# A change to a kernel

A Trainium2 kernel in Tile for eight cores. Each change is traced through the code before it is run; then its result is given, and at the end why.

## The inputs

From the reference program:

~~~python
kernel_name = 'mk_conv_preact_d2_conv_nchw1024_ae31a1'
~~~

The reference program's inputs, by name, type and shape, before any split over the cores:

~~~text
x: bfloat16 [128, 1024, 14, 14]
L1_conv_w1: bfloat16 [256, 1024, 1, 1]
L1_conv_w2: bfloat16 [256, 256, 3, 3]
L1_conv_w3: bfloat16 [1024, 256, 1, 1]
L1_conv_g1: bfloat16 [256]
L1_conv_b1: bfloat16 [256]
L1_conv_m1: bfloat16 [256]
L1_conv_v1: bfloat16 [256]
L1_conv_g2: bfloat16 [256]
L1_conv_b2: bfloat16 [256]
L1_conv_m2: bfloat16 [256]
L1_conv_v2: bfloat16 [256]
L1_conv_g3: bfloat16 [1024]
L1_conv_b3: bfloat16 [1024]
L1_conv_m3: bfloat16 [1024]
L1_conv_v3: bfloat16 [1024]
~~~

## The kernel

This version passes the check below.

~~~python
import concourse.tile as tile
from concourse import mybir, bass
from concourse.libnrt import (PhysicalAddress, get_dma_mask_from_physical,
                              logical_to_physical_core_id)
from concourse.masks import make_identity
POOL = mybir.EngineType.Pool
GROUPS = [list(range(8))]
BF, F32 = mybir.dt.bfloat16, mybir.dt.float32
ACT = mybir.ActivationFunctionType
ALU = mybir.AluOpType
S = 196
F = 8 * S
EPS = 1e-5
N_ROOT = 2
N_PEER = (128 - N_ROOT) // 7
REST = N_PEER - N_ROOT
SLOTS = 5
NEAR, FAR = (1, 2, 3), (4, 5, 6, 7)
def input_shard_spec():
    return {}
def route(arm):
    rank = arm.logical % 8
    me = int(arm) % 128
    root = logical_to_physical_core_id(arm.logical - rank, arm.node_id_4)
    pa = PhysicalAddress.from_phys(root, node_id=arm.node_id_4)
    mask = 0 if rank == 0 else get_dma_mask_from_physical(me, root)
    return rank, mask, {"pid": pa.pnc, "routing_id": pa.rid}
def leaves(arm):
    me = int(arm) % 128
    to = []
    for r in range(1, 8):
        phys = logical_to_physical_core_id(arm.logical + r, arm.node_id_4)
        pa = PhysicalAddress.from_phys(phys, node_id=arm.node_id_4)
        mask = get_dma_mask_from_physical(me, phys)
        to.append((mask & -mask, {"pid": pa.pnc, "routing_id": pa.rid}))
    return to
def image_of(rank, n):
    return N_ROOT * rank + n if n < N_ROOT else REST * rank + 8 * N_ROOT - REST - N_ROOT + n
def kernel(tc, ins, outs):
    nc = tc.nc
    v, act, pe = nc.vector, nc.scalar, nc.tensor
    xv = ins["x"].rearrange("n (p k) h w -> n p (k h w)", k=8)
    ov = outs[0].rearrange("n (p k) h w -> n p (k h w)", k=8)
    w1, w2, w3 = (ins[f"L1_conv_w{i}"] for i in (1, 2, 3))
    from contextlib import ExitStack
    with ExitStack() as es:
        const = es.enter_context(tc.sbuf_pool(name="const", bufs=1))
        work = es.enter_context(tc.sbuf_pool(name="work", bufs=2))
        small = es.enter_context(tc.sbuf_pool(name="small", bufs=3))
        psum = es.enter_context(tc.psum_pool(name="psum", bufs=2))
        pid = nc.sync.partition_id()
        bases = nc.sync.snap(pid * N_ROOT), nc.sync.snap(pid * REST)
        near = [const.tile([128, 3, F], BF, name=f"near{b}") for b in range(SLOTS)]
        far = [const.tile([128, 4, F], BF, name=f"far{b}") for b in range(SLOTS)]
        w1n = const.tile([128, 2, 1024], BF, name="w1n")
        w2n = const.tile([128, 2, 256 * 9], BF, name="w2n")
        w3n = const.tile([128, 8, 256], BF, name="w3n")
        xb = [const.tile([128, F], BF, name=f"x{b}") for b in range(N_ROOT)]
        xt = {}
        def load(n):
            xt[n] = xb[n % N_ROOT]
            return dict(out=xt[n][:], in_=xv[bass.ds(image_of(0, n) + bases[n >= N_ROOT], 1)].rearrange("n p f -> p (n f)"))
        nc.sync.dma_start(**load(0))
        nc.scalar.dma_start(out=w1n[:], in_=w1.rearrange("(p j) c h w -> p j (c h w)", j=2))
        nc.sync.dma_start(out=w2n[:], in_=w2.rearrange("(p j) i h w -> p j (i h w)", j=2))
        nc.scalar.dma_start(out=w3n[:], in_=w3.rearrange("(p k) i h w -> p k (i h w)", k=8))
        nc.sync.dma_start(**load(1))
        inv, sh = {}, {}
        for i, k in ((1, 2), (2, 2), (3, 8)):
            raw = const.tile([128, 4, k], BF, name=f"bn{i}")
            for a, c in enumerate("gbmv"):
                nc.gpsimd.dma_start(out=raw[:, a], in_=ins[f"L1_conv_{c}{i}"].rearrange("(p k) -> p k", k=k))
            inv[i] = const.tile([128, k], F32, name=f"inv{i}")
            sh[i] = const.tile([128, k], F32, name=f"sh{i}")
            sd = const.tile([128, k], F32, name=f"sd{i}")
            v.tensor_scalar(out=sd[:], in0=raw[:, 3], scalar1=EPS, scalar2=None, op0=ALU.add)
            act.activation(out=sd[:], in_=sd[:], func=ACT.Sqrt)
            v.reciprocal(out=sd[:], in_=sd[:])
            v.tensor_tensor(out=inv[i][:], in0=sd[:], in1=raw[:, 0], op=ALU.mult)
            v.tensor_tensor(out=sd[:], in0=inv[i][:], in1=raw[:, 2], op=ALU.mult)
            v.tensor_tensor(out=sh[i][:], in0=raw[:, 1], in1=sd[:], op=ALU.subtract)
        eps = const.tile([128, 1], F32, name="eps")
        v.memset(eps[:], EPS)
        ident = const.tile([128, 128], BF, name="ident")
        make_identity(nc, ident[:])
        avg = const.tile([128, 128], F32, name="avg")
        v.tensor_copy(out=avg[:].rearrange("p (g f) -> p g f", f=4),
                      in_=ident[:].rearrange("p (g f) -> p g f", f=4)[:, :, 0:1].to_broadcast([128, 32, 4]))
        g4 = const.tile([128, 128], F32, name="g4")
        v.memset(g4[:], 0.25)
        nc.gpsimd.affine_select(out=g4[:].rearrange("p (g f) -> p g f", f=4), in_=g4[:].rearrange("p (g f) -> p g f", f=4),
                                pattern=[[-4, 32], [0, 4]], compare_op=ALU.is_ge, fill=0.0, base=0, channel_multiplier=1)
        nc.gpsimd.affine_select(out=g4[:].rearrange("p (g f) -> p g f", f=4), in_=g4[:].rearrange("p (g f) -> p g f", f=4),
                                pattern=[[4, 32], [0, 4]], compare_op=ALU.is_ge, fill=0.0, base=3, channel_multiplier=-1)
        pads = [const.tile([128, 2, 16, 16], BF, name=f"pad{b}") for b in range(3)]
        for p in pads:
            nc.gpsimd.memset(p[:], 0.0)
        w1t = const.tile([128, 8, 256], BF, name="w1t")
        w2t = const.tile([128, 2, 9, 256], BF, name="w2t")
        w3t = const.tile([128, 2, 1024], BF, name="w3t")
        def turn(dst, blocks, engine):
            ps = psum.tile([128, len(blocks), 128], BF, name="tp", tag="tp", bufs=1)
            for b, blk in enumerate(blocks):
                pe.transpose(ps[:, b], blk, ident[:])
            if engine is act:
                act.copy(out=dst, in_=ps[:])
            else:
                v.tensor_copy(out=dst, in_=ps[:])
        w1b = w1n[:].rearrange("p j (q k) -> p j k q", k=8)
        w2b = w2n[:].rearrange("p j (q i t) -> p j i t q", i=2, t=9)
        w3b = w3n[:].rearrange("p k (q j) -> p k j q", j=2)
        def turn_w1():
            for h in range(2):
                turn(w1t[:, 4 * h:4 * h + 4].rearrange("p k (j o) -> p (k j) o", j=2),
                     [w1b[:, j, k] for k in range(4 * h, 4 * h + 4) for j in range(2)], (act, v)[h])
        def turn_w2():
            for i in range(2):
                for t0 in (0, 3, 6):
                    turn(w2t[:, i, t0:t0 + 3].rearrange("p t (j o) -> p (t j) o", j=2),
                         [w2b[:, j, i, t] for t in range(t0, t0 + 3) for j in range(2)], (act, v)[(t0 // 3 + i) % 2])
        def turn_w3():
            for j in range(2):
                turn(w3t[:, j].rearrange("p (k o) -> p k o", k=8), [w3b[:, k, j] for k in range(8)], (act, v)[j])
        xn, xa, h2, ot = {}, {}, {}, {}
        def norm(n):
            x = xt[n]
            st = small.tile([128, 4, 6], F32, name="st")
            for c in range(4):
                v.bn_stats(out=st[:, c], in_=x[:, c * 392:(c + 1) * 392])
            mv = small.tile([128, 2], F32, name="mv")
            v.bn_aggr(out=mv[:], in_=st[:].rearrange("p c s -> p (c s)"))
            v.scalar_tensor_tensor(out=mv[:, 1:2], in0=mv[:, 0:1], scalar=mv[:, 0:1], in1=mv[:, 1:2],
                                   op0=ALU.mult, op1=ALU.add)
            ps = psum.tile([128, 2], F32, name="gs", tag="gs", bufs=1)
            pe.matmul(ps[:], g4[:], mv[:], start=True, stop=True)
            m = small.tile([128, 2], F32, name="m")
            v.tensor_copy(out=m[:], in_=ps[:])
            c = small.tile([128, 12], F32, name="c")
            nv, sd, a, w, s, A, nm, bn, B = (c[:, i:i + 1] for i in range(9))
            v.scalar_tensor_tensor(out=nv, in0=m[:, 0:1], scalar=m[:, 0:1], in1=m[:, 1:2], op0=ALU.mult, op1=ALU.subtract)
            v.tensor_scalar(out=nv, in0=nv, scalar1=0.0, scalar2=None, op0=ALU.min)
            v.tensor_scalar(out=nm, in0=m[:, 0:1], scalar1=-1.0, scalar2=None, op0=ALU.mult)
            act.activation(out=sd, in_=nv, func=ACT.Sqrt, scale=-1.0, bias=eps[:])
            v.reciprocal(out=a, in_=sd)
            v.tensor_scalar(out=a, in0=a, scalar1=1.0 / S, scalar2=1.0, op0=ALU.mult, op1=ALU.add)
            v.scalar_tensor_tensor(out=w, in0=nv, scalar=a, in1=a, op0=ALU.mult, op1=ALU.mult)
            act.activation(out=sd, in_=w, func=ACT.Sqrt, scale=-1.0, bias=eps[:])
            v.reciprocal(out=s, in_=sd)
            v.tensor_tensor(out=s, in0=s, in1=a, op=ALU.mult)
            v.tensor_tensor(out=bn, in0=s, in1=nm, op=ALU.mult)
            xn[n] = work.tile([128, 8, S], BF, name="xn")
            v.tensor_scalar(out=xn[n][:].rearrange("p k s -> p (k s)"), in0=x[:], scalar1=s, scalar2=bn, op0=ALU.mult, op1=ALU.add)
            v.tensor_tensor(out=A, in0=s, in1=a, op=ALU.add)
            v.scalar_tensor_tensor(out=B, in0=A, scalar=1.0, in1=nm, op0=ALU.subtract, op1=ALU.mult)
            xa[n] = work.tile([128, F], BF, name="xa", bufs=3)
            act.activation(out=xa[n][:], in_=x[:], func=ACT.Identity, scale=A, bias=B)
        def conv1(n):
            ps = psum.tile([128, 2, S], F32, name="c1", tag="c1", bufs=1)
            for j in range(2):
                for k in range(8):
                    pe.matmul(ps[:, j], w1t[:, k, j * 128:(j + 1) * 128], xn[n][:, k], start=k == 0, stop=k == 7)
            sq = work.tile([128, 2, S], BF, name="sq")
            act.activation(out=sq[:], in_=ps[:], func=ACT.Square, bias=1.0)
            for j in range(2):
                v.tensor_scalar(out=pads[n % 3][:, j, 1:15, 1:15], in0=sq[:, j].rearrange("p (h w) -> p h w", w=14),
                                scalar1=inv[1][:, j:j + 1], scalar2=sh[1][:, j:j + 1], op0=ALU.mult, op1=ALU.add)
        def conv2(n):
            ps = psum.tile([128, 2, S], F32, name="c2", tag="c2", bufs=1)
            for j in range(2):
                last = None
                for i in range(2):
                    for t in range(9):
                        dy, dx = divmod(t, 3)
                        pe.matmul(ps[:, j].rearrange("p (h w) -> p h w", w=14), w2t[:, i, t, j * 128:(j + 1) * 128],
                                  pads[n % 3][:, i, dy:dy + 14, dx:dx + 14],
                                  start=i == 0 and t == 0, stop=i == 1 and t == 8)
            sq = work.tile([128, 2, S], BF, name="sq2")
            act.activation(out=sq[:], in_=ps[:], func=ACT.Square, bias=1.0)
            h2[n] = work.tile([128, 2, S], BF, name="h2")
            for j in range(2):
                v.tensor_scalar(out=h2[n][:, j], in0=sq[:, j], scalar1=inv[2][:, j:j + 1], scalar2=sh[2][:, j:j + 1],
                                op0=ALU.mult, op1=ALU.add)
        def conv3(n):
            t = work.tile([128, 8, S], BF, name="t")
            for q in range(2):
                ps = psum.tile([128, 2, 512], F32, name="c3", tag="c3", bufs=2)
                for k4 in range(4):
                    k = q * 4 + k4
                    dst = ps[:, k4 // 2, (k4 % 2) * S:(k4 % 2 + 1) * S]
                    for j in range(2):
                        pe.matmul(dst, w3t[:, j, k * 128:(k + 1) * 128], h2[n][:, j], start=j == 0, stop=j == 1)
                act.activation(out=t[:, q * 4:q * 4 + 4].rearrange("p (b e) s -> p b (e s)", e=2),
                               in_=ps[:, :, 0:2 * S], func=ACT.Square, bias=1.0)
            for k in range(8):
                v.tensor_scalar(out=t[:, k], in0=t[:, k], scalar1=inv[3][:, k:k + 1], scalar2=sh[3][:, k:k + 1],
                                op0=ALU.mult, op1=ALU.add)
            ot[n] = work.tile([128, F], BF, name="ot", bufs=4)
            v.tensor_tensor(out=ot[n][:], in0=t[:].rearrange("p k s -> p (k s)"), in1=xa[n][:], op=ALU.add)
        with tc.collective(replica_groups=GROUPS, shared_outs=[l[:] for l in near + far], sems=3 * SLOTS) as cc:
            dn, df, free = (cc.sems[i * SLOTS:(i + 1) * SLOTS] for i in range(3))
            def send(n):
                b = n % SLOTS
                for arm in tc.SwitchCoreId([POOL], n=128):
                    rank, mask, dst = route(arm)
                    if rank == 0:
                        if n == 0:
                            cc.wait_entry_barrier(synchronizes=[])
                        if n >= SLOTS:
                            for m, d in leaves(arm):
                                cc.remote_sem_update(free[b], dma_engine_mask=m, release=[near[b][:], far[b][:]], **d)
                        cc.wait_inc(dn[b], 48, acquire=[near[b][:]])
                        cc.wait_inc(df[b], 32, acquire=[far[b][:]])
                        continue
                    if n >= SLOTS:
                        cc.wait_inc(free[b], 1, block_collective=True)
                    if rank in NEAR:
                        cc.remote_dma(near[b][:, rank - 1], ot[n][:], remote_sem=dn[b], dma_engine_mask=mask, **dst)
                    else:
                        cc.remote_dma(far[b][:, rank - 4], ot[n][:], remote_sem=df[b], dma_engine_mask=mask, **dst)
            def move(n, nxt):
                nxt = nxt if N_ROOT <= nxt < N_PEER else None
                ld = load(nxt) if nxt is not None else None
                with tc.If(pid == 0) as c:
                    if n is not None:
                        b = n % SLOTS
                        if n < N_ROOT:
                            nc.sync.dma_start(out=ov[image_of(0, n)], in_=ot[n][:])
                        for r in NEAR:
                            nc.sync.dma_start(out=ov[image_of(r, n)], in_=near[b][:, r - 1])
                        for r in FAR:
                            nc.sync.dma_start(out=ov[image_of(r, n)], in_=far[b][:, r - 4])
                if ld is not None:
                    with c.Else():
                        nc.sync.dma_start(**ld)
            norm(0)
            turn_w1()
            conv1(0)
            norm(1)
            turn_w2()
            move(None, 2)
            for i in range(N_PEER + 1):
                if i == 1:
                    turn_w3()
                if i + 1 < N_PEER:
                    conv1(i + 1)
                if i >= 1:
                    conv3(i - 1)
                    send(i - 1)
                if i < N_PEER:
                    conv2(i)
                if i + 2 < N_PEER:
                    norm(i + 2)
                move(i - 1 if i >= 1 else None, i + 3)
~~~

## The check

Each version is built for the chip and then run in the instruction-level simulator with its race detector on. The run must end, and the outputs must be finite and agree with the reference within bounds. A version can fail by a data race, a semaphore race, a deadlock, NaN or inf, wrong values, a read of memory that it has not written, or a refusal by the build. The simulator fills memory that was never written with NaN and refuses most reads of bytes that still belong to an earlier tile. Tile gives a tile its slot at its first write; tiles of one tag take their slots in the order in which the code first writes them, while other ready work may be reordered; a deadlock over slots is found when the kernel is built.

## Change 1, to the kernel above

~~~diff
--- before.py
+++ after.py
@@ -60,34 +60,23 @@
         def load(n):
             xt[n] = xb[n % N_ROOT]
             return dict(out=xt[n][:], in_=xv[bass.ds(image_of(0, n) + bases[n >= N_ROOT], 1)].rearrange("n p f -> p (n f)"))
-        nc.sync.dma_start(**load(0))
-        nc.scalar.dma_start(out=w1n[:], in_=w1.rearrange("(p j) c h w -> p j (c h w)", j=2))
-        nc.sync.dma_start(out=w2n[:], in_=w2.rearrange("(p j) i h w -> p j (i h w)", j=2))
-        nc.scalar.dma_start(out=w3n[:], in_=w3.rearrange("(p k) i h w -> p k (i h w)", k=8))
-        nc.sync.dma_start(**load(1))
-        inv, sh = {}, {}
-        for i, k in ((1, 2), (2, 2), (3, 8)):
-            raw = const.tile([128, 4, k], BF, name=f"bn{i}")
-            for a, c in enumerate("gbmv"):
-                nc.gpsimd.dma_start(out=raw[:, a], in_=ins[f"L1_conv_{c}{i}"].rearrange("(p k) -> p k", k=k))
-            inv[i] = const.tile([128, k], F32, name=f"inv{i}")
-            sh[i] = const.tile([128, k], F32, name=f"sh{i}")
-            sd = const.tile([128, k], F32, name=f"sd{i}")
-            v.tensor_scalar(out=sd[:], in0=raw[:, 3], scalar1=EPS, scalar2=None, op0=ALU.add)
-            act.activation(out=sd[:], in_=sd[:], func=ACT.Sqrt)
-            v.reciprocal(out=sd[:], in_=sd[:])
-            v.tensor_tensor(out=inv[i][:], in0=sd[:], in1=raw[:, 0], op=ALU.mult)
-            v.tensor_tensor(out=sd[:], in0=inv[i][:], in1=raw[:, 2], op=ALU.mult)
-            v.tensor_tensor(out=sh[i][:], in0=raw[:, 1], in1=sd[:], op=ALU.subtract)
+        ident = const.tile([128, 128], BF, name="ident")
+        make_identity(nc, ident[:])
+        warm = const.tile([128, 1], F32, name="warm")
         eps = const.tile([128, 1], F32, name="eps")
         v.memset(eps[:], EPS)
-        ident = const.tile([128, 128], BF, name="ident")
-        make_identity(nc, ident[:])
-        avg = const.tile([128, 128], F32, name="avg")
-        v.tensor_copy(out=avg[:].rearrange("p (g f) -> p g f", f=4),
-                      in_=ident[:].rearrange("p (g f) -> p g f", f=4)[:, :, 0:1].to_broadcast([128, 32, 4]))
+        raw = const.tile([128, 4, 12], BF, name="raw")
+        nc.sync.dma_start(**load(0))
+        act.dma_start(out=w1n[:], in_=w1.rearrange("(p j) c h w -> p j (c h w)", j=2))
+        act.activation(out=warm[:], in_=eps[:], func=ACT.Sqrt)
+        nc.sync.dma_start(out=w2n[:], in_=w2.rearrange("(p j) i h w -> p j (i h w)", j=2))
+        nc.sync.dma_start(**load(1))
+        nc.sync.dma_start(out=w3n[:], in_=w3.rearrange("(p k) i h w -> p k (i h w)", k=8))
+        for a, c in enumerate("vgmb"):
+            for i, k0, k in ((1, 0, 2), (2, 2, 2), (3, 4, 8)):
+                act.dma_start(out=raw[:, a, k0:k0 + k], in_=ins[f"L1_conv_{c}{i}"].rearrange("(p k) -> p k", k=k))
         g4 = const.tile([128, 128], F32, name="g4")
-        v.memset(g4[:], 0.25)
+        nc.gpsimd.memset(g4[:], 0.25)
         nc.gpsimd.affine_select(out=g4[:].rearrange("p (g f) -> p g f", f=4), in_=g4[:].rearrange("p (g f) -> p g f", f=4),
                                 pattern=[[-4, 32], [0, 4]], compare_op=ALU.is_ge, fill=0.0, base=0, channel_multiplier=1)
         nc.gpsimd.affine_select(out=g4[:].rearrange("p (g f) -> p g f", f=4), in_=g4[:].rearrange("p (g f) -> p g f", f=4),
@@ -95,17 +84,31 @@
         pads = [const.tile([128, 2, 16, 16], BF, name=f"pad{b}") for b in range(3)]
         for p in pads:
             nc.gpsimd.memset(p[:], 0.0)
+        inv_all = const.tile([128, 12], F32, name="inv_all")
+        sh_all = const.tile([128, 12], F32, name="sh_all")
+        inv3b = const.tile([128, 8, S], BF, name="inv3b")
+        inv = {1: inv_all[:, 0:2], 2: inv_all[:, 2:4], 3: inv_all[:, 4:12]}
+        sh = {1: sh_all[:, 0:2], 2: sh_all[:, 2:4], 3: sh_all[:, 4:12]}
+        def batch_norms():
+            sd = const.tile([128, 12], F32, name="sd")
+            act.activation(out=sd[:], in_=raw[:, 0], func=ACT.Sqrt, bias=eps[:])
+            v.reciprocal(out=sd[:], in_=sd[:])
+            v.tensor_tensor(out=inv_all[:], in0=sd[:], in1=raw[:, 1], op=ALU.mult)
+            v.tensor_tensor(out=sd[:], in0=inv_all[:], in1=raw[:, 2], op=ALU.mult)
+            v.tensor_tensor(out=sh_all[:], in0=raw[:, 3], in1=sd[:], op=ALU.subtract)
+            nc.gpsimd.tensor_copy(out=inv3b[:], in_=inv[3].rearrange("p (k o) -> p k o", o=1).to_broadcast([128, 8, S]))
         w1t = const.tile([128, 8, 256], BF, name="w1t")
         w2t = const.tile([128, 2, 9, 256], BF, name="w2t")
         w3t = const.tile([128, 2, 1024], BF, name="w3t")
         def turn(dst, blocks, engine):
-            ps = psum.tile([128, len(blocks), 128], BF, name="tp", tag="tp", bufs=1)
+            bank = psum.tile([128, 2, 512], F32, name="c3", tag="c3", bufs=2)
+            ps = bank[:].rearrange("p a b -> p (a b)").bitcast(BF)[:, :128 * len(blocks)].rearrange("p (b o) -> p b o", o=128)
             for b, blk in enumerate(blocks):
                 pe.transpose(ps[:, b], blk, ident[:])
             if engine is act:
-                act.copy(out=dst, in_=ps[:])
+                act.copy(out=dst, in_=ps)
             else:
-                v.tensor_copy(out=dst, in_=ps[:])
+                v.tensor_copy(out=dst, in_=ps)
         w1b = w1n[:].rearrange("p j (q k) -> p j k q", k=8)
         w2b = w2n[:].rearrange("p j (q i t) -> p j i t q", i=2, t=9)
         w3b = w3n[:].rearrange("p k (q j) -> p k j q", j=2)
@@ -135,8 +138,9 @@
             pe.matmul(ps[:], g4[:], mv[:], start=True, stop=True)
             m = small.tile([128, 2], F32, name="m")
             v.tensor_copy(out=m[:], in_=ps[:])
-            c = small.tile([128, 12], F32, name="c")
-            nv, sd, a, w, s, A, nm, bn, B = (c[:, i:i + 1] for i in range(9))
+            c = small.tile([128, 16], F32, name="c")
+            nv, sd, a, w, s, A, nm, bn = (c[:, i:i + 1] for i in range(8))
+            B = small.tile([128, 1], F32, name="B")[:]
             v.scalar_tensor_tensor(out=nv, in0=m[:, 0:1], scalar=m[:, 0:1], in1=m[:, 1:2], op0=ALU.mult, op1=ALU.subtract)
             v.tensor_scalar(out=nv, in0=nv, scalar1=0.0, scalar2=None, op0=ALU.min)
             v.tensor_scalar(out=nm, in0=m[:, 0:1], scalar1=-1.0, scalar2=None, op0=ALU.mult)
@@ -152,8 +156,11 @@
             v.tensor_scalar(out=xn[n][:].rearrange("p k s -> p (k s)"), in0=x[:], scalar1=s, scalar2=bn, op0=ALU.mult, op1=ALU.add)
             v.tensor_tensor(out=A, in0=s, in1=a, op=ALU.add)
             v.scalar_tensor_tensor(out=B, in0=A, scalar=1.0, in1=nm, op0=ALU.subtract, op1=ALU.mult)
+            v.tensor_scalar(out=c[:, 8:16], in0=sh[3], scalar1=B, scalar2=None, op0=ALU.add)
             xa[n] = work.tile([128, F], BF, name="xa", bufs=3)
-            act.activation(out=xa[n][:], in_=x[:], func=ACT.Identity, scale=A, bias=B)
+            for k in range(8):
+                act.activation(out=xa[n][:, k * S:(k + 1) * S], in_=x[:, k * S:(k + 1) * S], func=ACT.Identity,
+                               scale=A, bias=c[:, 8 + k:9 + k])
         def conv1(n):
             ps = psum.tile([128, 2, S], F32, name="c1", tag="c1", bufs=1)
             for j in range(2):
@@ -191,13 +198,12 @@
                         pe.matmul(dst, w3t[:, j, k * 128:(k + 1) * 128], h2[n][:, j], start=j == 0, stop=j == 1)
                 act.activation(out=t[:, q * 4:q * 4 + 4].rearrange("p (b e) s -> p b (e s)", e=2),
                                in_=ps[:, :, 0:2 * S], func=ACT.Square, bias=1.0)
-            for k in range(8):
-                v.tensor_scalar(out=t[:, k], in0=t[:, k], scalar1=inv[3][:, k:k + 1], scalar2=sh[3][:, k:k + 1],
-                                op0=ALU.mult, op1=ALU.add)
+            v.tensor_tensor(out=t[:], in0=t[:], in1=inv3b[:], op=ALU.mult)
             ot[n] = work.tile([128, F], BF, name="ot", bufs=4)
             v.tensor_tensor(out=ot[n][:], in0=t[:].rearrange("p k s -> p (k s)"), in1=xa[n][:], op=ALU.add)
-        with tc.collective(replica_groups=GROUPS, shared_outs=[l[:] for l in near + far], sems=3 * SLOTS) as cc:
+        with tc.collective(replica_groups=GROUPS, shared_outs=[l[:] for l in near + far], sems=3 * SLOTS + 1) as cc:
             dn, df, free = (cc.sems[i * SLOTS:(i + 1) * SLOTS] for i in range(3))
+            told = cc.sems[3 * SLOTS]
             def send(n):
                 b = n % SLOTS
                 for arm in tc.SwitchCoreId([POOL], n=128):
@@ -207,9 +213,12 @@
                             cc.wait_entry_barrier(synchronizes=[])
                         if n >= SLOTS:
                             for m, d in leaves(arm):
-                                cc.remote_sem_update(free[b], dma_engine_mask=m, release=[near[b][:], far[b][:]], **d)
+                                cc.remote_sem_update(free[b], dma_engine_mask=m, local_sem=told,
+                                                     release=[near[b][:], far[b][:]], **d)
                         cc.wait_inc(dn[b], 48, acquire=[near[b][:]])
                         cc.wait_inc(df[b], 32, acquire=[far[b][:]])
+                        if n == N_PEER - 1:
+                            cc.wait_inc(told, 7 * (N_PEER - SLOTS), block_collective=True)
                         continue
                     if n >= SLOTS:
                         cc.wait_inc(free[b], 1, block_collective=True)
@@ -235,19 +244,24 @@
             norm(0)
             turn_w1()
             conv1(0)
+            batch_norms()
+            turn_w2()
             norm(1)
-            turn_w2()
+            conv2(0)
+            turn_w3()
+            conv1(1)
             move(None, 2)
-            for i in range(N_PEER + 1):
-                if i == 1:
-                    turn_w3()
-                if i + 1 < N_PEER:
+            move(None, 3)
+            for i in range(1, N_PEER + 1):
+                if i > 1 and i < N_PEER - 1:
                     conv1(i + 1)
-                if i >= 1:
-                    conv3(i - 1)
-                    send(i - 1)
+                conv3(i - 1)
+                send(i - 1)
                 if i < N_PEER:
                     conv2(i)
+                if i == 1:
+                    norm(2)
+                    conv1(2)
                 if i + 2 < N_PEER:
                     norm(i + 2)
-                move(i - 1 if i >= 1 else None, i + 3)
+                move(i - 1, i + 3)
~~~

### Trace

1. The diff, hunk by hunk.
 - Set-up: `ident`, `eps`, a new `warm`, and one `raw` [128, 4, 12] replace three `bn{i}` tiles. The per-layer inv/sh arithmetic and `avg` go. The load of `w3n` moves from the scalar to the sync queue, the parameter loads move from the gpsimd to the scalar queue, and `g4` is memset on gpsimd.
 - New `inv_all`, `sh_all`, `inv3b`; `inv` and `sh` become dicts of slices; the arithmetic moves into `batch_norms()`.
 - `turn` draws from tag `c3` through a bitcast view; tag `tp` disappears.
 - `norm`: `c` is widened to 16 columns, `B` gets its own tile, `c[:, 8:16]` is made from `sh[3]`, and eight activations replace one.
 - `conv3`: one multiply by `inv3b` replaces eight scale-and-shift operations.
 - Collective: one more semaphore, `told`, with a wait of `7 * (N_PEER - SLOTS)`.
 - Schedule: `batch_norms()`, `turn_w2()`, `conv2(0)`, `turn_w3()`, `conv1(1)` are emitted ahead of the loop, which starts at 1.

2. Constants: `N_PEER` = 126 // 7 = 18, `REST` = 16, and `told` waits for 7 * 13 = 91.

3. Set-up operands. `raw` order is "vgmb", so index 0 is the variance, 1 gamma, 2 mean and 3 beta. `batch_norms` uses `raw[:, 0]` in the Sqrt with `bias=eps[:]`, then `raw[:, 1]`, `raw[:, 2]`, `raw[:, 3]`. The columns 0:2, 2:4, 4:12 match k0 = 0, 2, 4. All twelve columns of all four rows are filled by DMAs, and the semaphores are Tile's to place. `warm` is written from `eps`, which is memset first. `avg` had no reader in the printed code. The formulas close.

4. PSUM for `turn`. A `c3` tile is 2 * 512 * 4 = 4096 bytes, two banks. Viewed as BF it holds 2048 elements, and the largest turn uses 8 * 128 = 1024 of them, 2048 bytes, so the transposes stay in the first bank. Each block starts at a multiple of 256 bytes with unit step and even length, which meets the pairing condition that the Trainium skill's PSUM page gives for transposes of 2-byte elements. Banks: `gs` 1, `c1` 1, `c2` 1, `c3` 2 * 2 = 4, 7 of 8 in all. Each turn is evacuated before its slot is taken again, and the copy reads only the bytes written. This closes.

5. Who writes `sh_all` and `inv_all` before the first read? The dict lines `inv = {1: inv_all[:, 0:2], ...}` and `sh = {...}` only make slices; they write nothing. The only writers are `v.tensor_tensor(out=inv_all[:], ...)` and `v.tensor_tensor(out=sh_all[:], ...)`, both inside `batch_norms()`. A definition emits nothing, so the call decides. The tail reads:
 `norm(0)` / `turn_w1()` / `conv1(0)` / `batch_norms()`.
 That is the only call.

6. First trip, `norm(0)`. It now contains `v.tensor_scalar(out=c[:, 8:16], in0=sh[3], scalar1=B, ...)`, with `sh[3]` = `sh_all[:, 4:12]`. At this point in the traced program no instruction has written `sh_all`. The passing kernel did not read `sh` in `norm`, and it computed `inv` and `sh` inline in the set-up, ahead of `norm(0)`.

7. Could a reorder save it? Dependencies come from the tile's access history in traced order. A read traced before the write gives at best a write-after-read edge, which holds the write back until the read is done; it does not move the write ahead. The slot is also given at the first write, so at the read `sh_all` has no slot at all. The suspicion does not close.

8. Second reader, `conv1(0)`, also ahead of the call: `scalar1=inv[1][:, j:j + 1], scalar2=sh[1][:, j:j + 1]` with j = 0, 1. Both `inv_all` and `sh_all` are unwritten there too. Even without the new line in `norm`, image 0 would meet the same fault.

9. What follows if the read were let through? Never-written SBUF is NaN in the simulator, so `c[:, 8:16]` and through it `xa[0]`, as well as `pads[0]`, would carry NaN. That is a consequence of the read; the read itself comes first.

10. The rest of `norm` and `conv3`. `nv, sd, a, w, s, A, nm, bn` take columns 0 to 7 and `c[:, 8:16]` the remainder, so no column is shared. Per block k, xa + inv3 * t with bias B + sh3[k] equals the old sum. `inv3b` is a gpsimd copy from SBUF to SBUF, legal since it touches no PSUM, and is emitted in `batch_norms()` ahead of `conv3(0)`. The algebra closes.

11. Loop order. conv1: 0, 1, then 2 at i = 1, then i + 1 = 3 to 17 for i = 2 to 16. norm: 0, 1, then 2 and 3 at i = 1, then 4 at i = 2, up to 17 at i = 15. conv2: 0, then 1 to 17. conv3: 0 to 17. Each producer precedes its consumer.
 Slots: `xa` has 3; `norm(3)` needs `xa[0]` free, read by `conv3(0)` earlier at i = 1. `xn` has 2; `norm(3)` needs `xn[1]`, read by `conv1(1)`. At a middle trip, i = 8, `norm(10)` needs `xn[8]`, read by `conv1(8)` at i = 7. Pads: `conv1(3)` at i = 2 reuses `pads[0]`, read by `conv2(0)`.
 Loads: `move(None, 2)` refills `xb[0]` after `norm(0)`, `move(None, 3)` refills `xb[1]` after `norm(1)`, and `move(0, 4)` comes after `norm(2)`. No slot cycle appears.

12. `told`. Root sends 7 updates for each n from 5 to 17, 13 * 7 = 91, which equals the wait if each local increment is 1. The size of that increment is not in the printed lines, so this stays open; it would be met only at the last image.

13. Weighing. The read of `sh_all` in `norm(0)`, followed by `inv_all` and `sh_all` in `conv1(0)`, precedes the only write on every schedule and every core. It is met with image 0, or already when the build looks for the tile's address, long before the open count of step 12. NaN would be only its echo. The forecast is a read of memory that was never written.

Verdict before the run: it reads memory that it has not written, or goes out of bounds (chance of passing: 3 in 100).

### Result

The version read memory that it had not written, or went out of bounds.

~~~text
concourse.bass_interp.WorkerFailure: Worker process crashed during simulation: 1 (exit code 1), 2 (exit code 1), 3 (exit code 1), 4 (exit code 1), 5 (exit code 1), 6 (exit code 1), 7 (exit code 1), 8 (exit code 1)
Worker 1 raised RuntimeError: Attempt to read data for sbuf tensor sh_all_161 (id: 30) accessed memory that's uninitialized
(The other workers' errors are in this exception's `raised`, and on stderr.)
~~~

## Trying a fix

Steps 6 and 13 found it: the message names sh_all_161, the tile behind `sh[3]`, on workers 1 to 8. Step 8 is the same slip in `conv1(0)`. Calling `batch_norms()` before `norm(0)` supplies both tiles to both readers; moving only the new line of `norm` would leave `conv1(0)` unmended.

~~~diff
--- before.py
+++ after.py
@@ -242,8 +242,8 @@
                     with c.Else():
                         nc.sync.dma_start(**ld)
+            batch_norms()
             norm(0)
             turn_w1()
             conv1(0)
-            batch_norms()
             turn_w2()
             norm(1)
~~~

`batch_norms()` reads only `raw` and `eps`, both filled in the set-up, and now writes `inv_all` and `sh_all` ahead of both readers. It adds no tile, so the space total stays, and it takes no PSUM slot. The early stop may have hidden a second fault: the count of 91 on `told`, which holds only if each local increment is 1, or the rounding of `inv3b` to BF. Neither is certain, but both look likely to hold. Chance of passing: 85 in 100.

The patched version passed the check.

The passing run confirms the order fault and that the hidden risks named, the count on `told` and the rounding of `inv3b`, pass the check; the patched version was not run on a chip. The patch cures both readers and gives up the place of `batch_norms()` behind `norm(0)`. "on workers 1 to 8" is too wide: eight workers crashed, but `sh_all_161` is named for Worker 1. "reads only `raw` and `eps`" omits `sd` and `inv_all`, which the function writes first.

## Why change 1 failed

The rule is the order of the code: Tile derives dependencies from the traced order, so it can hold a later write behind a read, but cannot move that write ahead of it. The runs bear this out. In the passing kernel the inline set-up ahead of `norm(0)` protected the reads in `conv1`, and `norm` read no `sh`.

A chip would be harmed: the first image on each core would be scaled and shifted by whatever bytes SBUF held.

The trace in hindsight. Steps 5 to 8 decided it, and they hold on the order of the call and its readers. Recounted: 18 images per peer core, 91 for `told`, 4096 bytes per `c3` tile, 7 banks.

Step 7's "at the read `sh_all` has no slot at all" did not stop the build: the build ended, and the simulator read at the tile's address and found its bytes unwritten. Step 13, "already when the build looks for the tile's address", offered a stop in the build only as an alternative, and it did not happen.

Step 12 rested on an unprinted increment size. The failing run does not settle it; the patched version keeps the same `told` lines and passes, so the check accepts that count.

To carry over. When inline set-up is moved into a function, find its call and check that every reader of the tiles it writes, including readers added by the same change, is emitted after that call; slices stored in a dict write nothing.
